# A change to a kernel

A Trainium2 kernel in Tile. Each change is traced through the code before it is run; then its result is given, and at the end why.

## The inputs

From the reference program:

~~~python
kernel_name = 'mk_xattn_ffn_d2_seqx_r4_4ac187'
~~~

The reference program's inputs, by name, type and shape:

~~~text
x: float32 [4, 1024, 256]
ctx_1024: float32 [4, 64, 256]
L0_xattn_conv_w: float32 [4, 256, 256]
L0_xattn_conv_b: float32 [256]
L0_ffn_routing_W: float32 [8, 256]
L0_ffn_expert_bias: float32 [8]
L0_ffn_sW1: float32 [256, 128]
L0_ffn_sb1: float32 [128]
L0_ffn_sW2: float32 [128, 256]
L0_ffn_sb2: float32 [256]
L0_ffn_rW1: float32 [8, 256, 128]
L0_ffn_rb1: float32 [8, 128]
L0_ffn_rW2: float32 [8, 128, 256]
L0_ffn_rb2: float32 [8, 256]
L1_xattn_Wq: float32 [256, 1024]
L1_xattn_bq: float32 [1024]
L1_xattn_Wk: float32 [256, 1024]
L1_xattn_bk: float32 [1024]
L1_xattn_Wv: float32 [256, 1024]
L1_xattn_bv: float32 [1024]
L1_xattn_Wo: float32 [1024, 256]
L1_xattn_bo: float32 [256]
L1_ffn_Wr: float32 [256, 8]
L1_ffn_W1: float32 [8, 256, 384]
L1_ffn_W2: float32 [8, 384, 256]
L1_ffn_W3: float32 [8, 256, 384]
~~~

## The kernel

This version passes the check below. Parts that the changes do not touch are left out, as marked.

~~~python
import math
from contextlib import ExitStack
import concourse.bass as bass
import concourse.tile as tile
from concourse import mybir
from concourse._compat import with_exitstack
from concourse.masks import make_identity
F32 = mybir.dt.float32
I32 = mybir.dt.int32
AF = mybir.ActivationFunctionType
ALU = mybir.AluOpType
AX = mybir.AxisListType
P = 128
B, T, D = 4, 1024, 256
NC = D // P
S = 64
GT = 4
GN = GT * P
E = 8
CONV = 512
RATE = 4
COMP = S // RATE
HEADS, HD = 16, 64
HP = HEADS // 2
HK = HEADS * S
HID = 384
NH = HID // P
# ... lines 28 to 39 stand in the diff
    for _ in main:
        next(side, None)
    for _ in side:
        pass
@with_exitstack
def kernel_body(
    ctx: ExitStack,
    tc: tile.TileContext,
    x: bass.AP,
    mem: bass.AP,
    conv_w: bass.AP,
    conv_b: bass.AP,
    routing_wT: bass.AP,
    expert_bias: bass.AP,
    sW1: bass.AP,
    sW2: bass.AP,
    rW1: bass.AP,
    rW2: bass.AP,
    b1T: bass.AP,
    sb2: bass.AP,
    rb2: bass.AP,
    WqT: bass.AP,
    bqT: bass.AP,
    Wk: bass.AP,
    bkT: bass.AP,
    Wv: bass.AP,
    bvT: bass.AP,
    Wo: bass.AP,
    bo: bass.AP,
    Wr: bass.AP,
    W1: bass.AP,
    W2: bass.AP,
    W3: bass.AP,
    out: bass.AP,
# ... lines 74 to 80 stand in the diff
    ps_o = ctx.enter_context(tc.tile_pool(name="ps_o", bufs=2, space=bass.MemoryType.PSUM))
    route = ctx.enter_context(tc.tile_pool(name="route", bufs=1))
    w0_stack = ctx.enter_context(ExitStack())
# ... lines 84 to 92 stand in the diff
    class Scratch:
        def __init__(self, b):
            self.b, self.at = b, 0
        def tile(self, shape, dtype, tag, name):
            dims = dict(zip("abc", shape[1:]))
            ap = spare(self.b, self.at, math.prod(dims.values()))[: shape[0]]
            self.at += math.prod(dims.values())
            return ap.rearrange(f"p ({' '.join(dims)}) -> p {' '.join(dims)}", **dims)
    def mm_tile(name):
# ... lines 102 to 108 stand in the diff
        xs = work0.tile([P, GT, D], F32, tag="xs", name=f"xs_{b}_{h}", bufs=3)
        lo, end = (COMP, CONV) if h == 0 else (CONV + S, T)
        full = (GT - 1) * P
        nc.sync.dma_start(xs[:, : GT - 1, :], x[b, lo : lo + full, :].rearrange("(j p) d -> p j d", p=P))
        nc.sync.dma_start(xs[: end - lo - full, GT - 1, :], x[b, lo + full : end, :])
        if h == 1:
            nc.sync.dma_start(xs[P - S :, GT - 1, :], mem[b])
        nc.sync.dma_start(xres[b][h], rows[b, h])
        xs_tiles[b, h] = xs
    l0_order = [(b, 1) for b in range(B)] + [(b, 0) for b in range(B)]
    for k in range(3):
        load_group(*l0_order[k])
    w1_0 = wpool.tile([P, E, NC, P], F32, tag="w1_0", name="w1_0")
    w2_0 = wpool.tile([P, E, D], F32, tag="w2_0", name="w2_0")
    b2_0 = wpool.tile([P, E, D], F32, tag="b2_0", name="b2_0")
    sw1 = work0.tile([P, NC, P], F32, tag="sw1", name="sw1", bufs=1)
# ... lines 125 to 128 left out
    rw_0 = work0.tile([P, NC, E], F32, tag="rw_0", name="rw_0", bufs=1)
# ... lines 130 to 135 left out
    nc.scalar.dma_start(sb2_r, sb2.unsqueeze(0))
# ... lines 137 to 140 left out
    half_c = const.tile([P, 2 * B * GT * 2], F32, tag="half_c", name="half_c")
    nc.gpsimd.memset(half_c, 0.5)
    before = const.tile([P, E, E], F32, tag="before", name="before")
# ... lines 144 to 146 left out
    wr_1 = const.tile([P, NC, E], F32, tag="wr_1", name="wr_1")
# ... lines 148 to 150 left out
    ones = const.tile([P, P], F32, tag="ones", name="ones")
    nc.gpsimd.memset(ones, 1.0)
    tri = const.tile([P, P], F32, tag="tri", name="tri")
    nc.gpsimd.memset(tri, 1.0)
    nc.gpsimd.affine_select(
        out=tri, in_=tri, compare_op=ALU.is_gt, fill=0.0, base=0, pattern=[[1, P]], channel_multiplier=-1
    )
    cap_c = const.tile([P, GT, E], F32, tag="cap_c", name="cap_c")
    for e in range(E):
        nc.gpsimd.memset(cap_c[:, :, e : e + 1], float(e * CAP))
    tile_i = const.tile([P, TILES], I32, tag="tile_i", name="tile_i")
    nc.gpsimd.iota(tile_i, [[1, TILES]], base=0, channel_multiplier=0)
    tile_n = const.tile([P, TILES], F32, tag="tile_n", name="tile_n")
    nc.gpsimd.tensor_copy(tile_n, tile_i)
    row_i = const.tile([P, 1], I32, tag="row_i", name="row_i")
    nc.gpsimd.iota(row_i, [[0, 1]], base=0, channel_multiplier=1)
    row_n = const.tile([P, 1], F32, tag="row_n", name="row_n")
    nc.gpsimd.tensor_copy(row_n, row_i)
    token_i = const.tile([P, 2 * B, GT], I32, tag="token_i", name="token_i")
    nc.gpsimd.iota(token_i.rearrange("p g j -> p (g j)"), [[P, 2 * B * GT]], base=0, channel_multiplier=1)
    last_rstd = []
    def ln_begin(src, parts, name):
# ... lines 173 to 176 left out
        n = len(parts)
        if min(parts) < P:
            nc.vector.memset(mv, 0.0)
        for j, p in enumerate(parts):
# ... lines 181 to 185 left out
    def ln_end(dst, src, parts, name, state, on_act=False):
        mv, rstd = state
        n = len(parts)
        if on_act:
            shift = small.tile([P, GT], F32, tag="shift", name=f"shift_{name}", bufs=4)
            nc.vector.scalar_tensor_tensor(shift[:, :n], mv[:, :n, 0], -1.0, rstd[:, :n], ALU.mult, ALU.mult)
            for j, p in enumerate(parts):
                nc.scalar.activation(
                    dst[:p, j, :], src[:p, j, :], AF.Identity, bias=shift[:p, j : j + 1], scale=rstd[:p, j : j + 1]
                )
            return
        for j, p in enumerate(parts):
            nc.vector.tensor_scalar(
                dst[:p, j, :], src[:p, j, :], mv[:p, j, 0:1], rstd[:p, j : j + 1], ALU.subtract, ALU.mult
# ... lines 200 to 207 stand in the diff
                nc.tensor.transpose(tr[:, j * P : (j + 1) * P], xn[:, j, c * P : (c + 1) * P], ident)
            nc.scalar.copy(xnT[:, c, :], tr)
        return xnT
    def gate_logits(xnT, w, name):
        ps = mm_tile(f"gl_{name}")
        for j in range(GT):
            for c in range(NC):
                nc.tensor.matmul(
                    ps[:, j * E : (j + 1) * E],
                    xnT[:, c, j * P : (j + 1) * P],
                    w[:, c, :],
                    start=(c == 0),
                    stop=(c == NC - 1),
                )
        return ps[:, : GT * E].rearrange("p (j e) -> p j e", e=E)
    def top2(a, name, each):
# ... lines 224 to 226 left out
        aj = a.unsqueeze(2).to_broadcast([P, GT, E, E])
        ae = a.unsqueeze(3).to_broadcast([P, GT, E, E])
        nc.vector.tensor_tensor(gt, aj, ae, ALU.is_gt)
        nc.vector.tensor_tensor(eq, aj, ae, ALU.is_equal)
        nc.vector.tensor_tensor(eq, eq, before.unsqueeze(1).to_broadcast([P, GT, E, E]), ALU.mult)
        nc.vector.tensor_tensor(gt, gt, eq, ALU.add)
        nc.vector.tensor_reduce(sel, gt, AX.X, ALU.add)
        for k in range(2):
# ... lines 235 to 242 stand in the diff
            self.n, self.pool = n, pool
            self.extra = EXTRA[n]
            self.xsorted = tc.dram_tile([ROWS, D + self.extra], F32, name=f"xsorted{n}")
            if self.extra:
                self.pos = self.keep([P, TILES], "pos")
            self.zero = self.keep([P, D + self.extra], "zero") if zero is None else zero
            nc.gpsimd.memset(self.zero, 0.0)
            self.pads = self.zero[:, D:]
            if not self.extra:
                self.ysorted = tc.dram_tile([TILES * P, D], F32, name=f"ysorted{n}")
                self.yrow = self.keep([P, 2 * B, GT, 2], "yrow", I32)
            self.choice = self.keep([P, 2 * B, GT, 2, E], "choice")
            self.row_of = self.keep([P, 2 * B, GT, 2], "row_of")
            self.logit = self.keep([P, 2 * B, GT, 2], "logit")
# ... lines 257 to 269 stand in the diff
        def keep(self, shape, name, dtype=F32):
# ... lines 271 to 277 stand in the diff
        yield
        cum = small.tile([P, GT, E], F32, tag="cum", name=f"cum_{name}")
        total = layer.keep([P, E], f"taken_{g}_")
        taken = layer.taken[-1]
        nc.vector.tensor_copy(cum[:, 0, :], taken)
        for j in range(GT):
            nc.vector.tensor_tensor(cum[:, j + 1, :] if j < GT - 1 else total, cum[:, j, :], sel[:, j, :], ALU.add)
        layer.taken.append(total)
        l2 = small.tile([P, GT, 2, E], F32, tag="l2", name=f"l2_{name}", bufs=1)
        nc.vector.tensor_tensor(l2, each, lg.unsqueeze(2).to_broadcast([P, GT, 2, E]), ALU.mult)
        nc.vector.tensor_reduce(layer.logit[:, g], l2, AX.X, ALU.add)
        ps = o_tile(f"rank_{name}")[:, : GT * E]
        nc.tensor.matmul(ps, tri, sel.rearrange("p j e -> p (j e)"), start=True, stop=False)
        nc.tensor.matmul(ps, ones, cum.rearrange("p j e -> p (j e)"), start=False, stop=True)
        yield
        place = small.tile([P, GT, E], F32, tag="place", name=f"place_{name}")
        nc.vector.tensor_tensor(place, ps.rearrange("p (j e) -> p j e", e=E), cap_c, ALU.add)
        mine = small.tile([P, GT, 2, E], F32, tag="mine", name=f"mine_{name}", bufs=1)
        nc.vector.tensor_tensor(mine, each, place.unsqueeze(2).to_broadcast([P, GT, 2, E]), ALU.mult)
        nc.vector.tensor_reduce(layer.row_of[:, g], mine, AX.X, ALU.add)
        slot = small.tile([P, GT, 2], I32, tag="slot", name=f"slot_{name}", bufs=3)
        nc.vector.tensor_copy(slot, layer.row_of[:, g])
        yield
        for j in range(GT):
            with tc.issue_after(last_rstd[-1].ins):
                for k in range(2):
                    dma = nc.gpsimd.indirect_dma_start(
                        out=layer.xsorted,
                        out_offset=bass.IndirectOffsetOnAxis(ap=slot[:, j, k : k + 1], axis=0),
# ... lines 307 to 313 stand in the diff
        for k in range(2):
            y = pool.tile([P, D], F32, tag="yk", name=f"yk{layer.n}_{g}{j}{k}", bufs=6)
            with tc.issue_after(last_rstd[-1].ins):
                nc.gpsimd.indirect_dma_start(
                    out=y,
                    out_offset=None,
                    in_=layer.ysorted,
                    in_offset=bass.IndirectOffsetOnAxis(ap=layer.yrow[:, g, j, k : k + 1], axis=0),
                )
# ... lines 323 to 329 stand in the diff
        for c in range(NC):
            nc.sync.dma_start(w1_0[:, :, c, :], rW1[:, c * P : (c + 1) * P, :].rearrange("e p f -> p e f"))
        tr = o_tile("b1r")[:E, :P]
        nc.tensor.transpose(tr, b1_c[:, :E], ident)
        b1r = spare(1, E * P, P)[:E]
        nc.scalar.copy(b1r, tr)
        yield
        nc.sync.dma_start(w2_0, rW2.rearrange("e p d -> p e d"))
        nc.sync.dma_start(b2_0, rb2.partition_broadcast(P))
        with tc.issue_after(last_rstd[-1].ins):
            for c in range(NC):
                nc.gpsimd.tensor_tensor(w1_0[:, :, c, :], w1_0[:, :, c, :], lastrow, ALU.subtract)
            nc.gpsimd.dma_start(w1_0[P - 1 :, :, NC - 1, :], b1r)
    def l0_memory(i):
        b, h = l0_order[i]
        xs = xs_tiles[b, h]
        parts = [P] * (GT - 1) + [P - COMP if h == 0 else P - S]
        state = ln_begin(xs, parts, f"m{i}")
        yield
        ln_end(xs, xs, parts, f"m{i}", state, on_act=True)
    def l0_norm(i):
        b, h = l0_order[i]
        xg, xs = xres[b][h], xs_tiles.pop((b, h))
        nc.vector.tensor_tensor(xg, xg, xs, ALU.add)
        xn = work0.tile([P, GT, D], F32, tag="xn", name=f"xn_a{i}", bufs=3)
        state = ln_begin(xg, [P] * GT, f"a{i}")
        yield
        ln_end(xn, xg, [P] * GT, f"a{i}", state, on_act=True)
        ready[0, i] = (xn, transposed(xn, f"a{i}", work0))
    def l0_logits(i):
        xn, xnT = ready.pop((0, i))
        gl = gate_logits(xnT, rw_0, f"a{i}")
        nc.gpsimd.memset(xn[:, :, D - 1 :], 1.0)
        ps = mm_tile(f"h_a{i}")
        for c in range(NC):
            nc.tensor.matmul(ps, sw1[:, c, :], xnT[:, c, :], start=(c == 0), stop=(c == NC - 1))
        sig = work0.tile([P, GN], F32, tag="sig", name=f"sig_a{i}")
        nc.scalar.activation(sig, ps, AF.Sigmoid, bias=sb1_c)
        ready[0, i] = (xn, gl, ps, sig)
    def l0_route(i):
        b, h = l0_order[i]
        xn, gl, ps, sig = ready.pop((0, i))
        lg = small.tile([P, GT, E], F32, tag="lg", name=f"lg_a{i}")
        nc.vector.tensor_tensor(lg, gl, eb_0.unsqueeze(1).to_broadcast([P, GT, E]), ALU.add)
        hT = work0.tile([P, GN], F32, tag="hT", name=f"hT_a{i}")
        nc.vector.scalar_tensor_tensor(hT, ps, sb1_c, sig, ALU.add, ALU.mult)
        ready[0, i] = hT
        yield
        yield from route_group(layer0, 2 * b + h, lg, xn, f"a{i}")
    def l0_shared(i):
        b, h = l0_order[i]
        xg, hT = xres[b][h], ready.pop((0, i))
        sums = []
        for j in range(0, GT, 2):
            po = mm_tile(f"y_a{i}_{j}")
            for k in range(2):
# ... lines 386 to 388 left out
                nc.tensor.matmul(y, ones[:1, :], sb2_r, start=False, stop=True)
            sums.append((po, xg[:, j : j + 2, :].rearrange("p j d -> p (j d)")))
        for po, both in sums:
            yield
            nc.vector.tensor_tensor(both, po, both, ALU.add)
# ... lines 394 to 411 left out
    def load_values(tab, i, n, top, engines):
        _, vals = nc.values_load_multi_w_load_instructions(
            tab[:, i : i + n], engines=engines, min_val=0, max_val=top, skip_runtime_bounds_check_because=WHY
        )
        return {i + k: v for k, v in enumerate(vals)}
    PE, DVE, SP = mybir.EngineType.PE, mybir.EngineType.DVE, mybir.EngineType.SP
    def l0_tiles(pool, table):
        first, offset = table
        step = 8
        rows, offs = {}, {}
# ... lines 422 to 425 left out
        def fetch(q):
# ... lines 427 to 431 left out
            xt = pool.tile([P, 2, D], F32, tag="xt", name=f"xt0_{q}", bufs=5)
# ... lines 433 to 435 left out
        def turn(q, xt):
            n = len(pairs[q])
            tr = mm_tile(f"xtr0_{q}")
            for k in range(n):
                for c in range(NC):
                    at = (k * NC + c) * P
# ... lines 442 to 445 left out
        def up(q, xT):
            n = len(pairs[q])
            ps = mm_tile(f"h0_{q}")[:, : n * P]
            for k, i in enumerate(pairs[q]):
                for c in range(NC):
                    w = w1[:, bass.ds(offs[i] + c * P, P)]
                    nc.tensor.matmul(
                        ps[:, k * P : (k + 1) * P], xT[:, k, c, :], w, start=(c == 0), stop=(c == NC - 1)
                    )
            sig = pool.tile([P, 2 * P], F32, tag="usig", name=f"usig0_{q}")
            u = pool.tile([P, 2 * P], F32, tag="u", name=f"u0_{q}")
            nc.scalar.activation(sig[:, : n * P], ps, AF.Sigmoid)
            nc.vector.tensor_tensor(u[:, : n * P], ps, sig[:, : n * P], ALU.mult)
# ... lines 459 to 467 left out
        def out_(q, uT):
# ... lines 469 to 471 left out
            for k, i in enumerate(pairs[q]):
                nc.tensor.matmul(
                    po[:, k * D : (k + 1) * D],
                    uT[:, k * P : (k + 1) * P],
                    w2[:, bass.ds(offs[i], D)],
# ... lines 477 to 479 left out
            for k, i in enumerate(pairs[q]):
                nc.vector.tensor_tensor(y[:, k, :], po[:, k * D : (k + 1) * D], b2[:, bass.ds(offs[i], D)], ALU.add)
            at = pairs[q][0] * P
            dst = layer0.ysorted[at : at + n * P, :].rearrange("(k p) d -> p k d", p=P)
            nc.sync.dma_start(dst, y[:, :n, :])
        ahead, last = 4, len(pairs)
        xts = {q: fetch(q) for q in range(ahead)}
        xTs = {q: turn(q, xts.pop(q)) for q in range(2)}
        uTs = {}
        for q in range(last + 1):
            if q + ahead < last:
                xts[q + ahead] = fetch(q + ahead)
# ... lines 492 to 499 left out
    def project(ctxT, w, bT, dst, name):
        for pr in range(HP):
            ps = mm_tile(f"{name}_{pr}")[:, :D]
            for c in range(NC):
                nc.tensor.matmul(
                    ps, w[:, c, pr * P : (pr + 1) * P], ctxT[:, c, :], start=(c == 0), stop=(c == NC - 1)
                )
            nc.scalar.activation(dst[:, pr, :], ps, AF.Identity, bias=bT[:, pr : pr + 1])
            yield
    def setup_keys(pool, ctxT, wk, wq, biases):
        kT = pool.tile([P, HP, B * S], F32, tag="kvT", name="kT")
        yield from project(ctxT, wk, biases[:, 1, :], kT, "k")
        last = pool.tile([P, HP, 1], F32, tag="last", name="last")
        nc.vector.tensor_copy(last, wq[:, :, D - 1 :])
        nc.vector.tensor_tensor(
            wq[:, :, : D - 1], wq[:, :, : D - 1], last.to_broadcast([P, HP, D - 1]), ALU.subtract
        )
        nc.vector.tensor_copy(wq[:, :, D - 1 :], biases[:, 0, :].unsqueeze(2))
        slots = big.rearrange("p (b n) -> p b n", b=B)
        for pr in range(0, HP, 2):
            for part in range(NC):
                off = OFF_M + part * HK
                for hh in range(2):
                    at = slice(hh * HD, (hh + 1) * HD)
                    ps = mm_tile(f"m_{pr}_{part}_{hh}")
                    for g in range(2):
                        w = wq[at, pr + g, part * P : (part + 1) * P]
                        nc.tensor.matmul(
                            ps[:, g * B * S : (g + 1) * B * S], w, kT[at, pr + g, :], start=True, stop=True
                        )
                    src = ps.rearrange("p (g b s) -> p g b s", g=2, b=B)
                    heads = slots[:, :, off + pr * P : off + (pr + 2) * P]
                    dst = heads.rearrange("p b (g h s) -> p g h b s", g=2, h=2)[:, :, hh]
                    nc.scalar.mul(dst, src, HD**-0.5)
                yield
    def setup_values(pool, ctxT, wv, wo, biases):
        vT = pool.tile([P, HP, B * S], F32, tag="kvT", name="vT")
        yield from project(ctxT, wv, biases[:, 2, :], vT, "v")
        for b in range(B):
            if b == 0:
                yield "v"
            for pr in range(0, HP, 2):
                for hh in range(2):
                    at = slice(hh * HD, (hh + 1) * HD)
                    ps = mm_tile(f"vo_{b}_{pr}_{hh}")
                    for g in range(2):
                        nc.tensor.matmul(
                            ps[at, g * D : (g + 1) * D],
                            vT[at, pr + g, b * S : (b + 1) * S],
                            wo[at, pr + g, :],
# ... lines 550 to 552 left out
                    dst = att(b, OFF_VO + pr * D, 2 * D, at)
                    if pr + hh == 0:
                        nc.vector.tensor_tensor(dst[:, :D], ps[at, :D], bo_bc[at, :], ALU.add)
                        nc.vector.tensor_copy(dst[:, D:], ps[at, D:])
                    else:
                        nc.scalar.copy(dst, ps[at, :])
                yield
# ... lines 560 to 566 stand in the diff
        ready[1, b, h] = transposed(xn, name, pool)
    def at_scores(pool, b, h, j):
        name = f"{b}{h}{j}"
        xnT = ready[1, b, h]
        L = pool.tile([P, HEADS, S], F32, tag="L", name=f"L_{name}", bufs=5)
        mx = small.tile([P, HEADS], F32, tag="mx", name=f"mx_{name}", bufs=4)
        sm = small.tile([P, HEADS], F32, tag="sm", name=f"sm_{name}", bufs=4)
        for half in range(2):
            ps = mm_tile(f"lg_{name}_{half}")
            for c in range(NC):
                m = att(b, OFF_M + c * HK + half * GN, GN)
                nc.tensor.matmul(
                    ps, xnT[:, c, j * P : (j + 1) * P], m, start=(c == 0), stop=(c == NC - 1)
                )
            heads = range(half * HP, (half + 1) * HP)
            nc.vector.tensor_reduce(
                mx[:, half * HP : (half + 1) * HP],
                ps.rearrange("p (g s) -> p g s", s=S),
# ... lines 585 to 588 left out
            for i, g in enumerate(heads):
                nc.scalar.activation(
                    L[:, g, :],
                    ps[:, i * S : (i + 1) * S],
# ... lines 593 to 597 left out
    def at_normalise(L, sm):
        nc.vector.reciprocal(sm, sm)
        nc.vector.tensor_tensor(L, L, sm.unsqueeze(2).to_broadcast([P, HEADS, S]), ALU.mult)
    def at_turn(pool, b, h, j, L):
        name = f"{b}{h}{j}"
        pT = pool.tile([P, HP, P], F32, tag="pT", name=f"pT_{name}")
        for half in range(2):
            tr = mm_tile(f"pt_{name}_{half}")
# ... lines 606 to 610 left out
    def at_out(b, h, j, pT):
        xg = xres[b][h]
        po = o_tile(f"ao_{b}{h}{j}")
        for pr in range(HP):
            nc.tensor.matmul(
                po,
                pT[:, pr, :],
                att(b, OFF_VO + pr * D, D),
                start=(pr == 0),
                stop=(pr == HP - 1),
            )
        nc.vector.tensor_tensor(xg[:, j, :], po, xg[:, j, :], ALU.add)
    def load_experts(n):
# ... lines 624 to 630 stand in the diff
            nc.sync.dma_start(part(OFF_W2, NH, D), W2[e].rearrange("(k p) d -> p k d", p=P))
    def l1_route(pool, b, h):
        name = f"c{b}{h}"
        xg = xres[b][h]
        g = 2 * b + h
        xn = pool.tile([P, GT, D + layer1.extra], F32, tag="xnr", name=f"xnr_{name}")
# ... lines 637 to 643 stand in the diff
        yield
        scatter = route_group(layer1, g, lg, xn, name)
        for _ in range(3):
            next(scatter)
        ex, lk = xn[:, :, D:], layer1.logit[:, g]
        w = small.tile([P, GT, 2], F32, tag="w", name=f"w_{name}")
        nc.vector.tensor_copy(ex[:, :, 0].bitcast(I32), token_i[:, g])
        nc.vector.tensor_copy(ex[:, :, 1], layer1.row_of[:, g, :, 0])
        nc.vector.tensor_tensor(w[:, :, 1], lk[:, :, 1], lk[:, :, 0], ALU.subtract)
        nc.scalar.activation(w[:, :, 1], w[:, :, 1], AF.Exp)
        nc.vector.tensor_scalar(w[:, :, 0], w[:, :, 1], 1.0, None, ALU.add)
        nc.vector.reciprocal(w[:, :, 0], w[:, :, 0])
# ... lines 656 to 679 stand in the diff
        upto = pool.tile([P, E, E], F32, tag="upto", name="upto")
# ... lines 681 to 710 stand in the diff
        shift = pool.tile([P, E], F32, tag="shift", name="shift")
        nc.vector.scalar_tensor_tensor(shift, begins, float(P), cap_c[:, 0, :], ALU.mult, ALU.subtract)
        k = 2 * B * GT * 2
        moved = pool.tile([P, k, E], F32, tag="moved", name="moved")
        at = pool.tile([P, k], F32, tag="at", name="at")
        nc.vector.tensor_tensor(
            moved,
            layer.choice.rearrange("p g j k e -> p (g j k) e"),
            shift.unsqueeze(1).to_broadcast([P, k, E]),
            ALU.mult,
        )
        nc.vector.tensor_reduce(at, moved, AX.X, ALU.add)
# ... lines 723 to 730 stand in the diff
            if i % step == 0:
                n = min(step, TILES - i)
# ... lines 733 to 739 stand in the diff
            tr = mm_tile(f"xtr_{i}")[:, :D]
            for c in range(NC):
                nc.tensor.transpose(tr[:, c * P : (c + 1) * P], xt[:, c * P : (c + 1) * P], ident)
            xT = pool.tile([P, NC, P], F32, tag="xT", name=f"xT_{i}", bufs=3)
            nc.scalar.copy(xT.rearrange("p c t -> p (c t)"), tr)
            return xT
        def up(i, xT):
# ... lines 747 to 755 stand in the diff
            nc.vector.tensor_tensor(u, u, ps_g, ALU.mult)
            return u
        def down(i, u):
            tr = mm_tile(f"utr_{i}")[:, :HID]
            for k in range(NH):
                nc.tensor.transpose(tr[:, k * P : (k + 1) * P], u[:, k * P : (k + 1) * P], ident)
# ... lines 762 to 764 left out
        def out_(i, uT):
            po = o_tile(f"yo_{i}")
            ex = exs.pop(i)
            wt = small.tile([P, 2], F32, tag="wt", name=f"wt_{i}", bufs=3)
            nc.vector.scalar_tensor_tensor(
                wt[:, :1], ex[:, 1:2], layer1.pos[:, i : i + 1], ex[:, 3:4], ALU.is_equal, ALU.mult
# ... lines 771 to 777 stand in the diff
            nc.gpsimd.indirect_dma_start(
                out=acc,
                out_offset=bass.IndirectOffsetOnAxis(ap=ex[:, :1].bitcast(I32), axis=0),
                in_=y,
                in_offset=None,
                compute_op=ALU.add,
            )
        ahead = 4
        xts = {i: fetch(i) for i in range(ahead)}
        xTs = {i: turn(i, xts.pop(i)) for i in range(2)}
        us, uTs = {}, {}
        for i in range(TILES + 1):
            if i + ahead < TILES:
# ... lines 791 to 796 stand in the diff
                xTs[i + 2] = turn(i + 2, xts.pop(i + 2))
            if i < TILES:
                uTs[i] = down(i, us.pop(i))
    ready = {}
    order = [(b, h) for b in range(B) for h in range(2)]
    setup_stack = ctx.enter_context(ExitStack())
    sp = setup_stack.enter_context(tc.tile_pool(name="setup", bufs=1, side="right"))
    def kv_weight(w, name):
        t = spare(B - 1, 0, NC * HK).rearrange("p (c f) -> p c f", c=NC)
        nc.sync.dma_start(t, w.rearrange("(c p) f -> p c f", p=P))
        return t
    def qo_weight(w, name):
        t = sp.tile([P, HP, D], F32, tag="wqo", name=name)
        nc.sync.dma_start(t, w.rearrange("(g p) d -> p g d", p=P))
        return t
    def setup():
        biases = sp.tile([P, 3, HP], F32, tag="biases", name="biases")
# ... lines 814 to 818 left out
        yield
        ctxT = sp.tile([P, NC, B * S], F32, tag="ctxT", name="ctxT")
        for c in range(NC):
# ... lines 822 to 825 left out
        yield
        yield from setup_keys(sp, ctxT, wk, wq, biases)
        wv, wo = kv_weight(Wv, "wv"), qo_weight(Wo, "wo")
        yield
        yield from setup_values(sp, ctxT, wv, wo, biases)
    also, held = setup(), []
    old = spare(2, 0, 2 * D).rearrange("p (k d) -> p k d", k=2)
    for b in range(B):
        nc.gpsimd.dma_start(old[(b % 2) * S : (b % 2 + 1) * S, b // 2, :], x[b, CONV : CONV + S, :])
    cw = spare(0, 0, RATE * NC * D).rearrange("p (r c o) -> p r c o", r=RATE, c=NC)
    nc.gpsimd.dma_start(cw, conv_w.rearrange("r (c p) o -> p r c o", p=P))
    cb = spare(2, 5 * D, D)[: B * COMP]
    nc.gpsimd.dma_start(cb, conv_b.partition_broadcast(B * COMP))
    comp = spare(2, 4 * D, D)[: B * COMP]
    def compress():
        layernorm(old, old, [P] * 2, "old")
        yield
        oldT = spare(2, 2 * D, 2 * D).rearrange("p (c t) -> p c t", c=NC)
        for c in range(NC):
# ... lines 845 to 849 left out
        steps = [(c, r) for c in range(NC) for r in range(RATE)]
        for c, r in steps:
            nc.tensor.matmul(
                po[: B * COMP, :],
# ... lines 854 to 858 left out
        yield
        nc.vector.tensor_tensor(comp, po[: B * COMP, :], cb, ALU.add)
    def step(gen):
        return next(gen, None)
    def fill(n):
        for _ in range(n):
            if not held:
                held.extend(k for k in [next(also)] if k)
    conv, experts = compress(), expert_weights()
    groups = len(l0_order)
    with tc.manual_schedule(engines={mybir.EngineType.DVE, mybir.EngineType.PE}):
        mem0, mem1, norm0 = l0_memory(0), l0_memory(1), l0_norm(0)
        for gen in (mem0, mem1, mem0, norm0, mem1, norm0, conv):
            step(gen)
        l0_logits(0)
        for i in range(groups):
            norm = l0_norm(i + 1) if i + 1 < groups else iter(())
            memory = l0_memory(i + 2) if i + 2 < groups else iter(())
            route_i = l0_route(i)
            if i == 1:
                step(conv)
            step(norm)
            if i + 3 < groups:
# ... lines 882 to 886 left out
            step(route_i)
            shared = l0_shared(i)
            step(shared)
            step(route_i)
            fill(0 if i == 0 else 2)
            step(norm)
            step(memory)
            step(route_i)
            step(shared)
            if i + 1 < groups:
                l0_logits(i + 1)
            if 0 < i < 3:
                step(experts)
            if i == 3:
                layer0.zero_spare()
            if i == 0:
                step(conv)
            step(route_i)
            step(memory)
            step(shared)
            if i > 0:
                for _ in behind:
                    pass
            behind = route_i
        for _ in behind:
            pass
# ... lines 913 to 915 left out
    with tc.tile_pool(name="tiles0", bufs=2) as lp:
        table = tile_table(layer0, Scratch(0))
        ends = next(table)
        for _ in table:
            pass
        l0_tiles(lp, ends)
        for _ in also:
            pass
        l0_weights()
# ... lines 925 to 936 stand in the diff
        lag = 2
        def feed(g):
            b, h = order[g]
            for half in range(2):
                for j in range(2):
                    combine(layer0, 2 * b + h, 2 * half + j, ap)
                yield
            yield from at_prep(ap, b, h)
        feeds = [feed(g) for g in range(groups)]
        routes = [l1_route(ap, b, h) for b, h in order]
        def go(gens, g):
            if 0 <= g < groups:
                next(gens[g], None)
        with tc.manual_schedule(engines={mybir.EngineType.PE, mybir.EngineType.Activation}):
            for _ in feeds[0]:
                pass
            go(feeds, 1)
            pending = []
            for t in range(len(tiles) + lag):
                g, s = divmod(t, GT)
                if t >= lag:
                    b, h, j, L, _ = pending.pop(0)
# ... lines 959 to 961 left out
                if s == 0:
                    go(routes, g - 2)
# ... lines 964 to 970 left out
                if s == 0:
                    go(feeds, g + 1)
                    go(routes, g - 2)
                elif s == 1:
                    go(feeds, g + 1)
                    for _ in range(2):
                        go(routes, g - 2)
                elif s == 2:
                    go(routes, g - 1)
                    for _ in range(2):
                        go(routes, g - 2)
                else:
# ... lines 983 to 994 stand in the diff
        nc.sync.dma_start(rows[at], acc[at, :])
def kernel(**inputs):
    import numpy as _np
    import concourse.bacc as _bacc
    from concourse.bass_utils import run_bass_kernel_spmd as _run
    a = {k: _np.asarray(v) for k, v in inputs.items()}
# ... lines 1001 to 1037 left out
    args.append(nc.dram_tensor("out_0_dram", (B, T, D), F32, kind="ExternalOutput").ap())
# ... lines 1039 to 1042 left out
~~~

## The check

Each version is built for the chip and then run in the instruction-level simulator with its race detector on. The run must end, and the outputs must be finite and agree with the reference within bounds. A version can fail by a data race, a semaphore race, a deadlock, NaN or inf, wrong values, a read of memory that it has not written, or a refusal by the build. The simulator fills memory that was never written with NaN and refuses most reads of bytes that still belong to an earlier tile. Tile gives a tile its slot at its first write; tiles of one tag take their slots in the order in which the code first writes them, while other ready work may be reordered; a deadlock over slots is found when the kernel is built.

## Change 1, to the kernel above

~~~diff
--- before.py
+++ after.py
@@ -28,12 +28,16 @@
 EPS = 1e-5
 OFF_M, OFF_VO = 0, NC * HK
 OFF_W3, OFF_W2, EXPERT = NC * HID, 2 * NC * HID, 2 * NC * HID + NH * D
+HEAD, HALF = 5, GT * D
 SLOT = max(OFF_VO + HP * D, 2 * EXPERT)
+SLOTS = HEAD * HALF + (B - 1) * SLOT
+TAIL = SLOTS + OFF_VO + HP * D
 WHY = "worked out from counts, which cannot leave these bounds"
 N = B * T
 CAP = N + P
 TILES = (2 * N + E * (P - 1)) // P
 SPARE = TILES - 2 * N // P
+EARLY, SEEN = 16, 5
 ROWS = E * CAP + SPARE * P
 EXTRA = (0, 4)
 def interleave(main, side):
@@ -74,7 +78,6 @@
 ):
     nc = tc.nc
     const = ctx.enter_context(tc.tile_pool(name="const", bufs=1))
-    xpool = ctx.enter_context(tc.tile_pool(name="xres", bufs=1))
     bigpool = ctx.enter_context(tc.tile_pool(name="big", bufs=1))
     small = ctx.enter_context(tc.tile_pool(name="small", bufs=2))
     ps_mm = ctx.enter_context(tc.tile_pool(name="ps_mm", bufs=6, space=bass.MemoryType.PSUM))
@@ -84,9 +87,9 @@
     wpool = w0_stack.enter_context(tc.tile_pool(name="w0", bufs=1))
     a_stack = w0_stack.enter_context(ExitStack())
     work0 = a_stack.enter_context(tc.tile_pool(name="work0", bufs=2))
-    big = bigpool.tile([P, B * SLOT], F32, tag="big", name="big")
+    big = bigpool.tile([P, TAIL + (2 * B - HEAD) * HALF], F32, tag="big", name="big")
     def att(b, lo, n, parts=slice(None)):
-        at = b * SLOT + lo
+        at = HEAD * HALF + b * SLOT + lo
         return big[parts, at : at + n]
     def spare(b, lo, n):
         return att(b, OFF_VO + lo, n)
@@ -102,7 +105,10 @@
         return ps_mm.tile([P, GN], F32, tag="mm", name=name)
     def o_tile(name):
         return ps_o.tile([P, D], F32, tag="o", name=name)
-    xres = [[xpool.tile([P, GT, D], F32, tag=f"x{b}{h}", name=f"x_{b}_{h}") for h in range(2)] for b in range(B)]
+    def half_batch(g):
+        at = g * HALF if g < HEAD else TAIL + (g - HEAD) * HALF
+        return big[:, at : at + HALF].rearrange("p (j d) -> p j d", d=D)
+    xres = [[half_batch(2 * b + h) for h in range(2)] for b in range(B)]
     rows = x.rearrange("b (h j p) d -> b h p j d", h=2, p=P)
     xs_tiles = {}
     def load_group(b, h):
@@ -200,8 +206,8 @@
             )
     def layernorm(dst, src, parts, name):
         ln_end(dst, src, parts, name, ln_begin(src, parts, name))
-    def transposed(xn, name, pool, tag="xnT"):
-        xnT = pool.tile([P, NC, GN], F32, tag=tag, name=f"xnT_{name}")
+    def transposed(xn, name, pool, tag="xnT", bufs=None):
+        xnT = pool.tile([P, NC, GN], F32, tag=tag, name=f"xnT_{name}", bufs=bufs)
         for c in range(NC):
             tr = mm_tile(f"tr_{name}_{c}")
             for j in range(GT):
@@ -235,8 +241,10 @@
             nc.vector.tensor_scalar(each[:, :, k, :], sel, float(k), None, ALU.is_equal)
         nc.vector.tensor_scalar(sel, sel, 2.0, None, ALU.is_lt)
         return sel
-    def unordered(inst, group):
+    def unordered(inst, group, other=None):
         tc.declare_no_dep(inst.ins, group=group, reason="disjoint rows")
+        if other:
+            tc.declare_no_dep(inst.ins, group=other, reason="disjoint rows")
         tc.add_to_no_dep_group(group, inst.ins)
     class Layer:
         def __init__(self, n, offsets, pool, zero=None):
@@ -257,13 +265,15 @@
             if n == 0:
                 self.weight = self.keep([P, 2 * B, GT, 2], "weight")
             self.first, self.offset = self.keep([1, TILES], "first", I32), self.keep([1, TILES], "offset", I32)
+            self.done = None
             self.behind = self.keep([1, E], "behind", I32)
             self.taken = [self.keep([P, E], "taken")]
             nc.gpsimd.memset(self.taken[0], 0.0)
-            self.last_off = sum(offsets)
+            self.last_off, self.base = max(offsets), offsets[0]
             self.off_c = self.keep([1, E], "off_c")
             for e in range(E):
-                nc.gpsimd.memset(self.off_c[:, e : e + 1], float((offsets + [0])[e]))
+                step = offsets[e + 1] - offsets[e] if e < E - 1 else 0
+                nc.gpsimd.memset(self.off_c[:, e : e + 1], float(step))
         def zero_spare(self):
             for k in range(SPARE):
                 self.zero_rows(E * CAP + k * P)
@@ -271,7 +281,7 @@
             return self.pool.tile(shape, dtype, tag=f"{name}{self.n}", name=f"{name}{self.n}")
         def zero_rows(self, at):
             rows = self.xsorted[at : at + P, :] if isinstance(at, int) else self.xsorted[bass.ds(at, P), :]
-            unordered(nc.sync.dma_start(rows, self.zero), f"scatter{self.n}")
+            unordered(nc.sync.dma_start(rows, self.zero), f"scatter{self.n}", f"fetch{self.n}")
     def route_group(layer, g, lg, xn, name):
         each = layer.choice[:, g]
         sel = top2(lg, name, each)
@@ -307,7 +317,7 @@
                         in_=xn[:, j, : D + layer.extra],
                         in_offset=None,
                     )
-                    unordered(dma, f"scatter{layer.n}")
+                    unordered(dma, f"scatter{layer.n}", f"fetch{layer.n}")
             yield
     def combine(layer, g, j, pool):
         xg = xres[g // 2][g % 2]
@@ -323,7 +333,7 @@
             nc.vector.scalar_tensor_tensor(
                 xg[:, j, :], y, layer.weight[:, g, j, k : k + 1], xg[:, j, :], ALU.mult, ALU.add
             )
-    layer0 = Layer(0, [NC * P] * (E - 1), route, spare(2, 6 * D, D + EXTRA[0]))
+    layer0 = Layer(0, [e * NC * P for e in range(E)], route, spare(2, 6 * D, D + EXTRA[0]))
     def expert_weights():
         lastrow = spare(1, 0, E * P).rearrange("p (e f) -> p e f", e=E)
         nc.sync.dma_start(lastrow, rW1[:, D - 1, :].partition_broadcast(P))
@@ -560,7 +570,7 @@
     def at_prep(pool, b, h):
         name = f"b{b}{h}"
         xg = xres[b][h]
-        xn = pool.tile([P, GT, D], F32, tag="xn", name=f"xn_{name}")
+        xn = pool.tile([P, GT, D], F32, tag="xn", name=f"xn_{name}", bufs=1)
         layernorm(xn, xg, [P] * GT, name)
         nc.vector.memset(xn[:, :, D - 1 :], 1.0)
         yield
@@ -624,7 +634,7 @@
         for i in range(2):
             e = 2 * n + i
             def part(lo, k, f):
-                at = n * SLOT + i * EXPERT + lo
+                at = places[n] + i * EXPERT + lo
                 return big[:, at : at + k * f].rearrange("p (c f) -> p c f", f=f)
             nc.sync.dma_start(part(0, NC, HID), W1[e].rearrange("(c p) f -> p c f", p=P))
             nc.sync.dma_start(part(OFF_W3, NC, HID), W3[e].rearrange("(c p) f -> p c f", p=P))
@@ -637,7 +647,7 @@
         layernorm(xn[:, :, :D], xg, [P] * GT, name)
         nc.sync.dma_start(acc[g * GN : (g + 1) * GN, :].rearrange("(j p) d -> p j d", p=P), xg)
         yield
-        xnT = transposed(xn, name, pool, "xnrT")
+        xnT = transposed(xn, name, pool, "xnrT", 1)
         yield
         lg = small.tile([P, GT, E], F32, tag="lg", name=f"lg_{name}")
         nc.vector.tensor_copy(lg, gate_logits(xnT, wr_1, name))
@@ -656,24 +666,42 @@
         nc.vector.tensor_tensor(ex[:, :, 2], w[:, :, 1], w[:, :, 0], ALU.mult)
         nc.vector.tensor_tensor(ex[:, :, 3], w[:, :, 0], ex[:, :, 2], ALU.subtract)
         yield from scatter
-    def tile_table(layer, pool):
+    def tile_table(layer, pool, early=False):
+        lo, n = (0, EARLY) if early else (EARLY if layer.done is not None else 0, TILES)
+        n -= lo
         ps = o_tile("counts")[:, :E]
-        nc.tensor.matmul(ps, ones, layer.taken[-1], start=True, stop=True)
+        nc.tensor.matmul(ps, ones, layer.taken[SEEN] if early else layer.taken[-1], start=True, stop=True)
         count = pool.tile([P, E], F32, tag="count", name="count")
         nc.vector.tensor_copy(count, ps)
-        behind_f = pool.tile([1, E], F32, tag="behind_f", name="behind_f")
-        behind = layer.behind
-        nc.vector.tensor_tensor(behind_f, count[:1], cap_c[:1, 0, :], ALU.add)
-        nc.vector.tensor_copy(behind, behind_f)
-        for v in load_values(behind, 0, E, E * CAP - P, [SP]).values():
-            layer.zero_rows(v)
+        if not early:
+            behind_f = pool.tile([1, E], F32, tag="behind_f", name="behind_f")
+            behind = layer.behind
+            nc.vector.tensor_tensor(behind_f, count[:1], cap_c[:1, 0, :], ALU.add)
+            nc.vector.tensor_copy(behind, behind_f)
+            for v in load_values(behind, 0, E, E * CAP - P, [SP]).values():
+                layer.zero_rows(v)
         tiles_of = pool.tile([P, E], F32, tag="tiles_of", name="tiles_of")
         more = pool.tile([P, E, N // P], F32, tag="more", name="more")
-        starts = tile_n[:, : N // P].unsqueeze(1).to_broadcast([P, E, N // P])
+        if early:
+            starts = tile_n[:, 1 : N // P + 1].unsqueeze(1).to_broadcast([P, E, N // P])
+        else:
+            starts = tile_n[:, : N // P].unsqueeze(1).to_broadcast([P, E, N // P])
         nc.vector.scalar_tensor_tensor(
-            more, starts, float(P), count.unsqueeze(2).to_broadcast([P, E, N // P]), ALU.mult, ALU.is_lt
+            more,
+            starts,
+            float(P),
+            count.unsqueeze(2).to_broadcast([P, E, N // P]),
+            ALU.mult,
+            ALU.is_le if early else ALU.is_lt,
         )
         nc.vector.tensor_reduce(tiles_of, more, AX.X, ALU.add)
+        skip = pool.tile([P, E], F32, tag="skip", name="skip")
+        nc.vector.tensor_scalar(skip, tiles_of, -float(P), float(CAP), ALU.mult, ALU.add)
+        if not early and layer.done is not None:
+            nc.vector.tensor_tensor(tiles_of, tiles_of, layer.done, ALU.subtract)
+            nc.vector.scalar_tensor_tensor(
+                skip[:, : E - 1], layer.done[:, 1:], float(P), skip[:, : E - 1], ALU.mult, ALU.add
+            )
         begins = pool.tile([P, E], F32, tag="begins", name="begins")
         parts = P if layer.extra else 1
         ends = pool.tile([parts, E], F32, tag="ends", name="ends")
@@ -681,30 +709,34 @@
         nc.vector.tensor_tensor(upto, before, tiles_of.unsqueeze(1).to_broadcast([P, E, E]), ALU.mult)
         nc.vector.tensor_reduce(begins, upto, AX.X, ALU.add)
         nc.vector.tensor_tensor(ends, begins[:parts], tiles_of[:parts], ALU.add)
-        past = pool.tile([parts, TILES, E], F32, tag="past", name="past")
+        past = pool.tile([parts, n, E], F32, tag="past", name="past")
         nc.vector.tensor_tensor(
             past,
-            ends.unsqueeze(1).to_broadcast([parts, TILES, E]),
-            tile_n[:parts].unsqueeze(2).to_broadcast([parts, TILES, E]),
+            ends.unsqueeze(1).to_broadcast([parts, n, E]),
+            tile_n[:parts, :n].unsqueeze(2).to_broadcast([parts, n, E]),
             ALU.is_le,
         )
-        skip = pool.tile([parts, E], F32, tag="skip", name="skip")
-        nc.vector.tensor_scalar(skip, tiles_of[:parts], -float(P), float(CAP), ALU.mult, ALU.add)
-        prod = pool.tile([parts, TILES, E], F32, tag="prod", name="prod")
-        tab = pool.tile([parts, TILES], F32, tag="tab", name="tab")
-        first, offset = layer.first, layer.offset
-        nc.vector.tensor_tensor(prod, past, skip.unsqueeze(1).to_broadcast([parts, TILES, E]), ALU.mult)
+        prod = pool.tile([parts, n, E], F32, tag="prod", name="prod")
+        tab = pool.tile([parts, n], F32, tag="tab", name="tab")
+        first, offset = layer.first[:, lo : lo + n], layer.offset[:, lo : lo + n]
+        nc.vector.tensor_tensor(prod, past, skip[:parts].unsqueeze(1).to_broadcast([parts, n, E]), ALU.mult)
         nc.vector.tensor_reduce(tab, prod, AX.X, ALU.add)
-        nc.vector.scalar_tensor_tensor(tab, tile_n[:parts], float(P), tab, ALU.mult, ALU.add)
+        nc.vector.scalar_tensor_tensor(tab, tile_n[:parts, :n], float(P), tab, ALU.mult, ALU.add)
+        if not early and layer.done is not None:
+            nc.vector.scalar_tensor_tensor(
+                tab, layer.done[:, :1].to_broadcast([P, n]), float(P), tab, ALU.mult, ALU.add
+            )
         nc.vector.tensor_copy(first, tab[:1])
-        off = pool.tile([1, TILES], F32, tag="off", name="off")
-        nc.vector.tensor_tensor(
-            prod[:1], past[:1], layer.off_c.unsqueeze(1).to_broadcast([1, TILES, E]), ALU.mult
-        )
+        off = pool.tile([1, n], F32, tag="off", name="off")
+        nc.vector.tensor_tensor(prod[:1], past[:1], layer.off_c.unsqueeze(1).to_broadcast([1, n, E]), ALU.mult)
         nc.vector.tensor_reduce(off, prod[:1], AX.X, ALU.add)
-        nc.vector.tensor_copy(offset, off)
+        nc.vector.tensor_scalar(offset, off, float(layer.base), None, ALU.add)
         if layer.extra:
-            nc.vector.tensor_scalar(layer.pos, tab, row_n, None, ALU.add)
+            nc.vector.tensor_scalar(layer.pos[:, lo : lo + n], tab, row_n, None, ALU.add)
+        if early:
+            layer.done = layer.keep([P, E], "done")
+            nc.vector.tensor_scalar(begins, begins, -1.0, float(EARLY), ALU.mult, ALU.add)
+            nc.vector.scalar_tensor_tensor(layer.done, begins, 0.0, tiles_of, ALU.max, ALU.min)
         yield first, offset
         if layer.extra:
             return
@@ -723,8 +755,9 @@
         nc.vector.tensor_tensor(
             layer.yrow.rearrange("p g j k -> p (g j k)"), at, layer.row_of.rearrange("p g j k -> p (g j k)"), ALU.add
         )
-    def l1_tiles(pool, table):
-        first, offset = table
+    def l1_tiles(pool, between):
+        first, offset = layer1.first, layer1.offset
+        weights = big
         step = 8
         rows, offs, exs = {}, {}, {}
         def fetch(i):
@@ -733,7 +766,9 @@
                 rows.update(load_values(first, i, n, ROWS - P, [SP]))
                 offs.update(load_values(offset, i, n, layer1.last_off, [PE]))
             xt = pool.tile([P, D + layer1.extra], F32, tag="xt", name=f"xt_{i}", bufs=8)
-            nc.sync.dma_start(xt, layer1.xsorted[bass.ds(rows[i], P), :])
+            dma = nc.sync.dma_start(xt, layer1.xsorted[bass.ds(rows[i], P), :])
+            if i < EARLY:
+                tc.add_to_no_dep_group("fetch1", dma.ins)
             return xt
         def turn(i, xt):
             exs[i] = xt[:, D:]
@@ -747,9 +782,9 @@
             ps_h, ps_g = mm_tile(f"h_{i}")[:, :HID], mm_tile(f"g_{i}")[:, :HID]
             for ps, lo in ((ps_h, 0), (ps_g, OFF_W3)):
                 for c in range(NC):
-                    w = big[:, bass.ds(offs[i] + lo + c * HID, HID)]
+                    w = weights[:, bass.ds(offs[i] + lo + c * HID, HID)]
                     nc.tensor.matmul(ps, xT[:, c, :], w, start=(c == 0), stop=(c == NC - 1))
-            sig = pool.tile([P, HID], F32, tag="usig", name=f"usig_{i}")
+            sig = pool.tile([P, HID], F32, tag="usig", name=f"usig_{i}", bufs=1)
             u = pool.tile([P, HID], F32, tag="u", name=f"u_{i}")
             nc.scalar.activation(sig, ps_h, AF.Sigmoid)
             nc.vector.tensor_tensor(u, ps_h, sig, ALU.mult)
@@ -771,7 +806,7 @@
             )
             nc.vector.tensor_tensor(wt[:, 1:], wt[:, :1], ex[:, 2:3], ALU.add)
             for k in range(NH):
-                w = big[:, bass.ds(offs[i] + OFF_W2 + k * D, D)]
+                w = weights[:, bass.ds(offs[i] + OFF_W2 + k * D, D)]
                 nc.tensor.matmul(po, uT[:, k, :], w, start=(k == 0), stop=(k == NH - 1))
             y = pool.tile([P, D], F32, tag="y", name=f"y_{i}", bufs=4)
             nc.vector.tensor_scalar(y, po, wt[:, 1:], None, ALU.mult)
@@ -791,6 +826,7 @@
                 xts[i + ahead] = fetch(i + ahead)
             if i < TILES:
                 us[i] = up(i, xTs.pop(i))
+            next(between, None)
             if i > 0:
                 out_(i - 1, uTs.pop(i - 1))
             if i + 2 < TILES:
@@ -925,12 +961,14 @@
     w0_stack.close()
     setup_stack.close()
     route1 = ctx.enter_context(tc.tile_pool(name="route1", bufs=1))
-    layer1 = Layer(1, [EXPERT + (SLOT - 2 * EXPERT if e % 2 else 0) for e in range(E - 1)], route1)
+    places = [HEAD * HALF + n * SLOT for n in range(B - 1)] + [0]
+    layer1 = Layer(1, [places[e // 2] + e % 2 * EXPERT for e in range(E)], route1)
     acc = tc.dram_tile([N + P, D], F32, name="acc")
     nc.gpsimd.iota(layer1.pads[:, :1].bitcast(I32), [[0, 1]], base=N, channel_multiplier=1)
     nc.gpsimd.memset(layer1.pads[:, 1:2], -1.0)
     layer1.zero_spare()
     tp = ctx.enter_context(tc.tile_pool(name="table", bufs=1, side="right"))
+    lp = ctx.enter_context(tc.tile_pool(name="l1", bufs=2, side="right"))
     with tc.tile_pool(name="att", bufs=2) as ap:
         tiles = [(b, h, j) for b, h in order for j in range(GT)]
         groups = len(order)
@@ -983,12 +1021,23 @@
                     go(feeds, g + 2)
                 if s == 2 and g % 2 == 0 and 0 < g < groups:
                     load_experts(g // 2 - 1)
-            load_experts(B - 1)
-            for g in range(groups):
-                for _ in routes[g]:
+                if (g, s) == (groups - 1, 0):
+                    load_experts(B - 1)
+                if (g, s) == (SEEN + 2, 2):
+                    for _ in tile_table(layer1, tp, early=True):
+                        pass
+            for _ in routes[-2]:
+                pass
+            def rest():
+                for _ in range(4):
+                    yield next(routes[-1])
+                for _ in routes[-1]:
                     pass
-    with tc.tile_pool(name="l1", bufs=2) as lp:
-        l1_tiles(lp, next(tile_table(layer1, tp)))
+                yield
+                for _ in tile_table(layer1, tp):
+                    pass
+            next(routes[-1])
+            l1_tiles(lp, rest())
     rows = out.rearrange("b t d -> (b t) d")
     for g in range(2 * B):
         at = slice(g * GN, (g + 1) * GN)
~~~

### Trace

1. Hunks in order.
 - Constants: adds `HEAD`, `HALF`, `SLOTS`, `TAIL`, `EARLY`, `SEEN`.
 - `xpool` is removed. `big` grows to `TAIL + (2 * B - HEAD) * HALF`, and `att` is shifted by `HEAD * HALF`.
 - `xres` becomes slices of `big` through `half_batch`.
 - `transposed` takes `bufs`. `unordered` takes a second group, `fetch{n}`, used by zero rows and scatters.
 - `Layer`: `done`, `base`, and stepwise `off_c` from absolute offsets; layer 0's offsets are rewritten to match.
 - `at_prep`'s `xn` and the route's `xnrT` go to one buffer. `load_experts` uses `places`.
 - `tile_table` is split into an early call (tiles 0 to 15) and a final call.
 - `l1_tiles` takes `between`, joins `fetch1` for `i < EARLY`, and `usig` has one buffer.
 - Layer 1 gets new places, and `l1` opens on the right beside `att`.
 - The loop tail runs the last route inside `l1_tiles`.

2. Layout of `big`. OFF_VO = 2048, EXPERT = 1536 + 768 = 2304, SLOT = max(4096, 4608) = 4608, HALF = 1024. Residual halves 0 to 4 lie at 0..5120. Slots start at 5120, 9728, 14336 and 18944. TAIL = 18944 + 4096 = 23040, halves 5 to 7 follow, and the width is 26112. `att(3, ...)` and `spare(3, 0, 2048)` end at 23040, exactly TAIL. `Scratch(0)` needs about 2230 columns from 7168, ending near 9398, below 9728. These slices do not collide.

3. Which other lines address `big` without going through `att`? The printed ones are `load_experts` (changed), `up` and `out_` of layer 1 (changed to `weights`), and in `setup_keys`: `slots = big.rearrange("p (b n) -> p b n", b=B)`. No hunk touches that last line. Earlier `big` was exactly `B * SLOT` wide, so n was 4608 and slot b began where `att(b, 0, ...)` began. Now 26112 / 4 = 6528 divides evenly, so the rearrange is accepted with n = 6528 and no shift.

4. Running the writes of `setup_keys`. `heads = slots[:, :, off + pr * P : off + (pr + 2) * P]`, with `off` 0 or 1024 and `pr` 0, 2, 4, 6, covers columns 0..2048 of each block. The absolute ranges are b=0: 0..2048; b=1: 6528..8576; b=2: 13056..15104; b=3: 19584..21632. Block 0 lands on residual halves 0 and 1.

5. Running the reads. `at_scores` takes `m = att(b, OFF_M + c * HK + half * GN, GN)`. For b=0, c=0, half=0 that is 5120..5632; half 1 is 5632..6144; c=1 begins at 6144. Is there another writer of 5120..6528? Residual halves below the slots end at 5120. Every `spare` of batch 0 starts at 5120 + 2048 = 7168. `setup_values` writes `att(b, OFF_VO + ...)`, also from 7168. `load_experts(0)` fills 5120 onward, but `if s == 2 and g % 2 == 0 and 0 < g` makes it wait for g = 2, while tile (0,0,0) is scored first. So 5120..5632 has no writer in the printed lines before the first score matmul reads it. Tile orders accesses by bytes, so it cannot supply the missing write. This holds on every schedule.

6. Could those bytes hold old finite data? `big` is the only printed tile of `bigpool`, which stays open through the kernel, so no earlier tile is shown leaving data there. The bytes keep the simulator's fill.

7. Residual replacement otherwise. `load_experts(3)` writes 0..4608 at (7, 0), over halves 0 to 3 and part of 4. Half 4's last `at_out` is at t = 21, and `routes[4]` takes its first step at (5, 2). Later users read `acc` instead, and Tile orders the overwrite after those readers. That suspicion closes.

8. Early table. `taken[5]` is the count after groups 0 to 4: 5120 choices, so at least 33 full tiles, above 16. Is a fetched row possibly written later? The compare uses starts 1..32 times 128 with `is_le`, so only full tiles count, while later scatters land at or beyond the counts. The fetches only join the group and declare nothing on their own side, so on the printed lines they still follow the scatters emitted before them.

9. Final table. The sum of `skip` over e' < e is e*CAP - P*sum(t) + P*sum(done[1..e]). With P*done[0] added, tile j of expert e starts at e*CAP + (done[e] + j - begins)*P, as needed. Spare index: at most 54 - 48 = 6, with SPARE = 7. `fetch(16)` is issued at i = 12, after the table at i = 5. The `off_c` sums plus base 5120 give expert 6 at 0 and expert 7 at 2304; the maximum is 16640, and 16640 + 2304 = 18944 is within `big`.

10. `rest`: `l1_route` yields seven times, one taken before `l1_tiles`, four in the loop, and the remainder drained. No StopIteration escapes `next(routes[-1])`. Group 7's `acc` write is issued before any accumulating DMA.

11. Space in bytes: `big` 104448, att 59520, l1 about 23168, table 5440, route1 4864, route 4000, together about 201440 of the 212992 that remain after the scratch the Trainium skill's SBUF page sets aside. That leaves about 11.5 KB for const and small. Several of their tiles are in left-out lines, so the exact total cannot be formed and no refusal follows.

12. Weighing. Step 5 is certain: the first layer 1 score matmul reads 5120..5632 of `big`, never written, because the keys were placed with stride 6528 from 0. The damage to halves 0 and 1 in step 4 would give finite errors, but unwritten operands show up as a stop or NaN before any comparison. The forecast is a read of unwritten memory, with NaN as the same fault's other face.

Verdict before the run: it reads memory that it has not written, or goes out of bounds (chance of passing: 3 in 100).

### Result

The version read memory that it had not written, or went out of bounds.

~~~text
RuntimeError: Attempt to read data for sbuf tensor big_79 (id: 6) accessed memory that's uninitialized
~~~

## Trying a fix

Steps 3 to 5 found it: the uninitialized bytes of `big_79` are the keys that `at_scores` reads from 5120, while `slots` still splits all 26112 columns from 0 with stride 6528. The view must start at `HEAD * HALF` and span `B * SLOT`, matching `att`.

~~~diff
--- before.py
+++ after.py
@@ -526,5 +526,5 @@
         )
         nc.vector.tensor_copy(wq[:, :, D - 1 :], biases[:, 0, :].unsqueeze(2))
-        slots = big.rearrange("p (b n) -> p b n", b=B)
+        slots = big[:, HEAD * HALF : HEAD * HALF + B * SLOT].rearrange("p (b n) -> p b n", b=B)
         for pr in range(0, HP, 2):
             for part in range(NC):
~~~

The view covers 5120..23552, inside 26112, with stride 4608, so each batch's 2048 key columns land where `att` reads them and residual halves 0 and 1 are left alone. The last block overlaps the tail, but only its first 2048 columns are written. No storage is added. The remaining risk is a fault hidden later, in the early fetches declared unordered with scatters or in the split table; a pass is expected. Chance of passing: 83 in 100.

The patched version passed the check.

The pass confirms that moving the view cures the fault: the key writes now land where `att` reads. It adds no ordering and gives up no part of the change; the printed code shows no other place to mend. The patched version was not run on a chip. One forecast clause, "only its first 2048 columns are written", holds for writes through `slots`; `setup_values` and the residual loads also write in that last block.

## Why change 1 failed

The rule that decides the case comes from the code: bytes that a matmul multiplies must first be written at the address at which they are read. Before the change `big` was exactly `B * SLOT` = 18432 wide, and `att` had no shift, so a view over the whole width gave the same addresses as `att`. No shape check protects that match once the width and the start change.

A chip would be harmed too, by the code: scores would use unrelated bytes, and block 0 overwrites half 1 of the residual, loaded at the start. Not run.

The trace in hindsight. Step 3 found the unshifted rearrange, and steps 4 and 5 decided the case. Step 3's list "The printed ones are" is short by `half_batch`, which also slices `big` directly; step 2 had placed it.

The failing result settles that the build accepted the layout and that an unwritten read came first. The message names `big` but no columns; the columns come from the code, and the patch, which changes only the key view, bears them out. The overwriting in step 4 is absent from the patched version. The pass leaves no failure for the check to show in the early table, the final table or the space sum of steps 8, 9 and 11, though no run tested those hunks alone. Step 11 rested partly on left-out lines and could not form the total.

To carry over. When a buffer is widened and its regions are shifted, check every access that forms its address without the offset helper. A view that takes its start or its stride from the whole buffer is easy to miss, since a rearrange that still divides evenly builds and can write to other addresses than the helper reads.
